# A change to a kernel

A Trainium2 kernel in raw Bass. Each change is traced through the code before it is run; then its result is given, and at the end why.

## The inputs

From the reference program:

~~~python
kernel_name = 'mk_gnn_preln_d2_gnn_r16_a24de4'
~~~

The reference program's inputs, by name, type and shape:

~~~text
x: float32 [6250, 256]
src: int32 [100000]
dst: int32 [100000]
L0_gnn_W0_self: float32 [256, 256]
L0_gnn_W0_neigh: float32 [256, 256]
L0_gnn_b0: float32 [256]
L0_gnn_W1_self: float32 [256, 256]
L0_gnn_W1_neigh: float32 [256, 256]
L0_gnn_b1: float32 [256]
L0_gnn_W2_self: float32 [256, 256]
L0_gnn_W2_neigh: float32 [256, 256]
L0_gnn_b2: float32 [256]
L1_gnn_Wq: float32 [256, 256]
L1_gnn_bq: float32 [256]
L1_gnn_Wk: float32 [256, 256]
L1_gnn_bk: float32 [256]
L1_gnn_Wv: float32 [256, 256]
L1_gnn_bv: float32 [256]
L1_gnn_Wo: float32 [256, 256]
L1_gnn_bo: float32 [256]
L1_gnn_W1: float32 [256, 512]
L1_gnn_b1: float32 [512]
L1_gnn_W2: float32 [512, 256]
L1_gnn_b2: float32 [256]
L1_gnn_bn1_g: float32 [256]
L1_gnn_bn1_b: float32 [256]
L1_gnn_bn2_g: float32 [256]
L1_gnn_bn2_b: float32 [256]
~~~

## The kernel

This version passes the check below. Parts that the changes do not touch are left out, as marked.

~~~python
from contextlib import ExitStack
import concourse.bass as bass
from concourse import mybir
P = 128
ALU = mybir.AluOpType
ACT = mybir.ActivationFunctionType
AX = mybir.AxisListType
F32 = mybir.dt.float32
BF16 = mybir.dt.bfloat16
I32 = mybir.dt.int32
BIG = 1.0e30
EPS = 1e-5
SLOPE = 0.2
HEADS = 8
BJ = 4
BE = P * BJ
SLOTS = 7
AHEAD = 4
CHUNKS = 14
def gnn_kernel(nc, x, src, dst, sage_w, sage_b, Wq, bq, Wk, bk, Wv, bv, Wo, bo, W1, b1, W2, b2,
               bn1_g, bn1_b, bn2_g, bn2_b, out):
    N, D = x.shape
    E = src.shape[0]
    DF = W1.shape[1]
    C = D // HEADS
    KD, KF = D // P, DF // P
    NT = -(-N // P)
    NP = NT * P
    NL = N - (NT - 1) * P
    NB = -(-E // BE)
    EP = NB * BE
    VS = D + HEADS
    AUX = 2 * HEADS + 1
    CB = NB // CHUNKS
    CE = CB * BE
    CP = CHUNKS * HEADS
    COLS = NB * BJ
    BT = 4
    BN = BT * P
    BATCHES = NT // BT
    GO = 7
    ROUNDS = NB // SLOTS
    assert NB % SLOTS == 0 and NB % CHUNKS == 0 and KD == 2 and CP <= P
# ... lines 44 to 50 stand in the diff
    vs_table = dram("vs_table", (NP, VS))
    v_edges = dram("v_edges", (NB, P, BJ * D))
    dst_ext = dram("dst_ext", (1, EP + 2), I32)
    src_ext = dram("src_ext", (1, EP), I32)
    with ExitStack() as ctx:
        def sb(name, shape, dt=F32):
            return ctx.enter_context(nc.sbuf_tensor(name, shape, dt))
        def ps(name, shape):
            return ctx.enter_context(nc.psum_tensor(name, shape, F32))
        def sem(name):
            return ctx.enter_context(nc.semaphore(name))
        hN_words, ring_words = NT * D, SLOTS * BJ * VS
        T = CE + 2
        arena_words = 4 * T + T // 2 + 2 * COLS * HEADS
        arena = sb("arena", [P, arena_words])
        o_late = 2 * T
        h_nodes = arena[:, 0:hN_words].rearrange("p (t d) -> p t d", d=D)
        o_ring = hN_words
        ring = arena[:, o_ring:o_ring + ring_words].rearrange("p (s w) -> p s w", w=VS)
        o_w = o_ring + ring_words
        w_sage = arena[:, o_w:o_w + 3 * 2 * KD * D].rearrange("p (l k d) -> p l k d", l=3, k=2 * KD)
        o_q = o_w + 3 * 2 * KD * D
        w_qkv = arena[:, o_q:o_q + KD * 3 * D].rearrange("p (k d) -> p k d", k=KD)
        x_rows_o = o_q + KD * 3 * D
        dst_b = arena[:, 0:SLOTS * BE].bitcast(I32).rearrange("p (s e) -> p s e", e=BE)
        alpha_t = arena[0:CP, 0:CE]
        fwd_t = arena[0:CP, T:T + CE]
        bwd_t = arena[0:CP, 2 * T:2 * T + CE]
        dst_t = arena[0:CP, 3 * T:4 * T].bitcast(I32)
        keep_t = arena[0:CP, 4 * T:4 * T + T // 2].bitcast(BF16)
        alpha_k = arena[:, T:T + COLS * HEADS].rearrange("p (k q) -> p k q", q=CP)
        max_e = arena[:, 2 * T:2 * T + COLS * HEADS].rearrange("p (k h) -> p k h", h=HEADS)
        o_se = 4 * T + T // 2
        s_src = arena[:, o_se:o_se + COLS * HEADS].rearrange("p (k h) -> p k h", h=HEADS)
        s_dst = arena[:, o_se + COLS * HEADS:o_se + 2 * COLS * HEADS].rearrange("p (k h) -> p k h", h=HEADS)
        aux_e = arena[:, 0:COLS * AUX].rearrange("p (k a) -> p k a", a=AUX)
        assert COLS * AUX <= 2 * T and x_rows_o + 7 * D <= o_se and ring_words <= 2 * COLS * HEADS
        h_cols = arena[:, o_late:o_late + hN_words].rearrange("p (t f n) -> p t f n", f=KD, n=P)
        v_ring = arena[:, o_se:o_se + SLOTS * BJ * (D + AUX)].rearrange("p (s w) -> p s w", w=D + AUX)
        o_f1 = o_late + hN_words
        f1 = arena[:, o_f1:o_f1 + 2 * KF * BN].rearrange("p (i m n) -> p i m n", i=2, m=KF)
        sums = arena[:, COLS * AUX:COLS * AUX + D + AUX]
        assert o_f1 + 2 * KF * BN <= o_se and COLS * AUX + D + AUX <= o_late
        o_late_w = o_se + SLOTS * BJ * (D + AUX)
        w_o = arena[:, o_late_w:o_late_w + KD * D].rearrange("p (k d) -> p k d", k=KD)
        w_1 = arena[:, o_late_w + KD * D:o_late_w + KD * (D + DF)].rearrange("p (k d) -> p k d", k=KD)
        w_2 = arena[:, o_late_w + KD * (D + DF):o_late_w + KD * (D + DF) + KF * D].rearrange("p (k d) -> p k d", k=KF)
        assert o_late_w + KD * (D + DF) + KF * D <= arena_words
        b_sage = sb("b_sage", [1, 3, D])
        b_qkv = arena[:, x_rows_o:x_rows_o + 3 * D]
        hln = arena[:, x_rows_o + 3 * D:x_rows_o + 4 * D]
        lhs_q = arena[:, x_rows_o + 4 * D:x_rows_o + 5 * D].rearrange("p (k n) -> p k n", n=P)
        cols = sb("cols", [P, 5 * KD + KF + KD])
        ident = sb("ident", [P, P])
# ... lines 105 to 110 left out
        zero_r = sb("zero_r", [P, D + AUX], BF16)
        ones_row = sb("ones_row", [1, P])
        src_e = sb("src_e", [P, COLS + SLOTS * BJ], I32)
        dst_i = sb("dst_i", [P, COLS], I32)
        dst_e = sb("dst_e", [P, COLS])
        idx = sb("idx", [P, 2, SLOTS * BJ], I32)
        onehot = sb("onehot", [P, BJ, P])
# ... lines 118 to 125 stand in the diff
        qk = sb("qk", [P, 2 * D])
        vs_tile = sb("vs_tile", [P, VS])
        small = sb("small", [P, 64])
        bn6 = sb("bn6", [P, KD, NT, 6])
        bn2 = sb("bn2", [P, NT, 2])
        rstd = sb("rstd", [P, NT])
        shift = sb("shift", [P, NT])
        crow = tiles3[0:1, 0:6 * CP].rearrange("a (k q) -> a k q", k=6)
        ccol = sb("ccol", [P, 8])
        banks = ps("banks", [P, 8, 512])
        agg, dense, dense2, aux_ps = (banks[:, i, :] for i in (0, 2, 3, 4))
        tp, tp_q = (banks[:, i, :].rearrange("p (k n) -> p k n", n=P) for i in (1, 5))
        qk_ps = banks[:, 6, :]
# ... lines 139 to 143 left out
        def col(name, k):
            return cols[:, col_of[name][0] + k:col_of[name][0] + k + 1]
        const_in = sem("const_in")
        ext_in = sem("ext_in")
        edges_in = sem("edges_in")
        pads_made = sem("pads_made")
        passed = sem("passed")
# ... lines 151 to 157 stand in the diff
                eng.wait_ge(semaphore, value)
        def first_and_rest(eng, n, body):
            body(0)
            with eng.Fori(1, n) as t:
                body(t)
        def pipeline(eng, n, depth, step):
            for t in range(depth):
                step(t)
            with eng.Fori(depth, n) as t:
# ... lines 167 to 169 left out
        def there(t):
            return not isinstance(t, int) or 0 <= t < NT
# ... lines 172 to 178 left out
        for i, (w, b) in enumerate(((Wq, bq), (Wk, bk), (Wv, bv))):
            setup_dmas.append((w_qkv[:, :, i * D:(i + 1) * D], w.rearrange("(k p) n -> p k n", p=P)))
            setup_dmas.append((b_qkv[:, i * D:(i + 1) * D], b.rearrange("(a d) -> a d", a=1).broadcast_to([P, D])))
        for name, (at, k, v) in col_of.items():
            for i in range(k):
                setup_dmas.append((cols[:, at + i:at + i + 1], v[i * P:(i + 1) * P].rearrange("(p a) -> p a", a=1)))
        CONSTS = 16 * len(setup_dmas)
        def setup_sync(sp):
            sp.dma_start(dst_ext[0:1, 1:1 + E].rearrange("a (r c) -> (a r) c", r=32),
# ... lines 188 to 210 stand in the diff
            pool.iota(node_id[:], [[P, NT]], 0, 1, allow_small_or_imprecise_dtypes=True).then_inc(consts_made, 1)
            pool.memset(zero_l[:], 0.0).then_inc(consts_made, 1)
            pool.memset(zero_r[:], 0.0).then_inc(consts_made, 1)
# ... lines 214 to 225 stand in the diff
                step[0] += 1
# ... lines 227 to 300 stand in the diff
                     turned=NT, lhs_made=NT, out_done=NT, h_made=NT, stored=16 * NT, landed=16 * BJ * ROUNDS)
        W = {n: sem(n) for n in TOTAL if n != "landed"}
        landed = [sem(f"landed{s}") for s in range(SLOTS)]
        x_in = sem("x_in")
        x1_stats = sem("x1_stats")
        def since(name, w, v):
            return v + w * TOTAL[name]
        def gathers(pool, w, table, width, may_fill):
            IR = SLOTS * BJ
            def stage_indices(first, half):
                pool.tensor_copy(idx[:, half, :], src_e[:, bass.ds(first, IR)]).then_inc(W["staged"], 1)
# ... lines 312 to 314 left out
            def rounds(i2):
                for half in range(2):
                    i = i2 * 2 + half
                    pool.wait_ge(W["staged"], since("staged", w, i + 1))
                    for s in range(SLOTS):
                        may_fill(i, s)
                        apart(pool)
                        for j in range(BJ):
                            k = s * BJ + j
                            pool.indirect_dma_start(ring[:, k, 0:width], None, table,
                                                    bass.IndirectOffsetOnAxis(idx[:, half, k:k + 1], 0)).then_inc(landed[s], 16)
                    stage_indices((i + 1) * IR, 1 - half)
            first_and_rest(pool, ROUNDS // 2, rounds)
        def pairs_of(eng, i):
            return eng.value_load(need[0:1, bass.ds(i, 1)], min_val=0, max_val=BJ * (NB + NT + 1))
        def relay(sp, w):
            sp.sem_inc(W["slots_free"], AHEAD)
            with sp.Fori(0, ROUNDS) as i:
                for s in range(SLOTS):
                    sp.wait_ge(W["onehot_used"], since("onehot_used", w, pairs_of(sp, i * SLOTS + s + AHEAD)))
# ... lines 335 to 337 left out
        def span(eng, t):
            b0 = eng.value_load(tile_block[0:1, bass.ds(t, 1)], min_val=0, max_val=NB - 1)
            b1 = eng.value_load(tile_block[0:1, bass.ds(t + 1, 1)], min_val=0, max_val=NB - 1)
            return b0, b1
        def base_and_span(dve, w, t):
            b0, b1 = span(dve, t)
            if w > 0 or not isinstance(t, int) or t > 0:
                dve.wait_ge(W["onehot_made"], since("onehot_made", w, (b0 + t) * BJ))
            dve.tensor_scalar(iota_t[:], iota_n[:], tile_base[:, bass.ds(t, 1)], None, ALU.add).then_inc(W["base_moved"], 1)
            return b0, b1
        def onehots(dve, w, t, b0, b1, behind_first=None):
            dve.wait_ge(W["base_moved"], since("base_moved", min(w, 3), t + 1))
            apart(dve)
            def of_block(b):
                for j in range(BJ):
                    dve.wait_ge(W["onehot_used"], since("onehot_used", w, (b + t) * BJ + j + 1))
                    dve.tensor_scalar(onehot[:, j, :], iota_t[:], dst_e[:, bass.ds(b * BJ + j, 1)], None,
                                      ALU.is_equal).then_inc(W["onehot_made"], 1)
            if behind_first is None:
                with dve.Fori(b0, b1 + 1) as b:
                    of_block(b)
            else:
                of_block(b0)
                behind_first()
                with dve.If(b0 < b1):
# ... lines 363 to 370 stand in the diff
        def sage_sync(sp, l):
# ... lines 372 to 380 stand in the diff
                b0, b1 = span(pe, t)
                wait(pe, W["mean_made"], since("mean_made", l, t))
                pe.matmul(agg[:, 0:D + 1], zero_l[:], zero_r[:, 0:D + 1], start=True, stop=False)
                with pe.Fori(b0, b1 + 1) as b:
                    pe.wait_ge(W["rows_ready"], since("rows_ready", l, b + 1))
                    for j in range(BJ):
                        pe.wait_ge(W["onehot_made"], since("onehot_made", l, (b + t) * BJ + j + 1))
                        pe.matmul(agg[:, 0:D + 1], onehot[:, j, :], ring[:, (b % SLOTS) * BJ + j, 0:D + 1],
                                  start=False, stop=False).then_inc(W["onehot_used"], 1)
                pe.matmul(agg[:, 0:D + 1], zero_l[:], zero_r[:, 0:D + 1], start=False, stop=True).then_inc(W["agg_done"], 1)
            def turn(t):
                wait(pe, W["lhs_made"], since("lhs_made", l, t))
                pe.wait_ge(W["self_made"], since("self_made", l, t + 1))
                for k in range(KD):
                    pe.transpose(tp[:, KD + k, :], h_self[:, k * P:(k + 1) * P], ident[:])
                pe.wait_ge(W["mean_made"], since("mean_made", l, t + 1))
                for k in range(KD):
                    last = pe.transpose(tp[:, k, :], mean[:, k * P:(k + 1) * P], ident[:])
                last.then_inc(W["turned"], 1)
            def products(t):
                wait(pe, W["h_made"], since("h_made", l, t))
                pe.matmul(dense[:, 0:D], ones_row[:], b_sage[0:1, l, :], start=True, stop=False)
# ... lines 403 to 425 left out
        def sage_vector(dve, l):
            def means(t):
                dve.wait_ge(W["agg_done"], since("agg_done", l, t + 1))
                dve.tensor_scalar(small[:, 0:1], agg[:, D:D + 1], 1.0, None, ALU.max).then_inc(W["deg"], 1)
                dve.wait_ge(W["deg"], since("deg", l, 2 * t + 1))
                dve.reciprocal(small[:, 1:2], small[:, 0:1]).then_inc(W["deg"], 1)
                dve.wait_ge(W["deg"], since("deg", l, 2 * t + 2))
                wait(dve, W["turned"], since("turned", l, t))
                dve.tensor_scalar(mean[:], agg[:, 0:D], small[:, 1:2], None, ALU.mult).then_inc(W["mean_made"], 1)
            def residual(t):
                dve.wait_ge(x_in, 16 * t + 16)
                dve.wait_ge(W["out_done"], since("out_done", l, t + 1))
                dve.tensor_tensor(h_nodes[:, t, :], dense[:, 0:D], x_tile[:], ALU.add).then_inc(W["h_made"], 1)
                dve.wait_ge(W["h_made"], since("h_made", l, t + 1))
                apart(dve)
                dve.bn_stats(stats6, h_nodes[:, t, :]).then_inc(x1_stats, 1)
                dve.wait_ge(x1_stats, 2 * t + 1)
                apart(dve)
                dve.bn_aggr(mean_var, stats6).then_inc(x1_stats, 1)
                dve.wait_ge(x1_stats, 2 * t + 2)
                dve.tensor_scalar(var_eps, mean_var[:, 1:2], EPS, None, ALU.add).then_inc(Q["var"], 1)
# ... lines 447 to 466 left out
        def sage_scalar(act, l):
            to = (tables[l + 1].rearrange("(t p) d -> t p d", p=P) if l < 2 else x1_dram)
            def own_rows(t):
                wait(act, W["turned"], since("turned", l, t))
                act.activation(h_self[:], h_nodes[:, t, :], ACT.Copy).then_inc(W["self_made"], 1)
# ... lines 472 to 475 left out
            def store(t):
                act.wait_ge(W["h_made"], since("h_made", l, t + 1))
                act.dma_start(to[t], h_nodes[:, t, :]).then_inc(W["stored"], 16)
            def step(t):
                own_rows(t)
                take_turned(t)
                act.wait_ge(W["out_done"], since("out_done", l, t + 1))
                apart(act)
                act.activation(h_nodes[:, t, :], dense[:, 0:D], ACT.Relu).then_inc(W["h_made"], 1)
# ... lines 485 to 491 stand in the diff
            def last_layer_step(t):
                if there(t - 6):
                    values_out_scalar(act, t - 6)
                if there(t - 1):
                    own_rows(t - 1)
                if there(t - 4):
                    norm_scalar(act, t - 4)
# ... lines 499 to 512 left out
        Q = {n: sem(f"q_{n}") for n in ("var", "sqrt", "fold", "h_made", "turned", "lhs_made", "out_done",
                                        "taken", "step", "s_made", "hln_out", "vs_out")}
        stats6, mean_var, var_eps, root, scale1, shift1 = (
            small[:, a:b] for a, b in ((40, 46), (46, 48), (48, 49), (49, 50), (50, 51), (51, 52)))
        def norm_fold_vector(dve, t):
# ... lines 518 to 520 left out
            dve.reciprocal(scale1, root).then_inc(Q["fold"], 1)
            dve.wait_ge(Q["fold"], 2 * t + 1)
            dve.scalar_tensor_tensor(shift1, mean_var[:, 0:1], -1.0, scale1, ALU.mult, ALU.mult).then_inc(Q["fold"], 1)
            dve.wait_ge(Q["fold"], 2 * t + 2)
            apart(dve)
        def norm_scalar(act, t):
            wait(act, Q["turned"], t)
            wait(act, Q["hln_out"], 16 * t)
            act.wait_ge(Q["fold"], 2 * t + 2)
            apart(act)
            act.activation(hln, h_nodes[:, t, :], ACT.Relu, bias=shift1, scale=scale1).then_inc(Q["h_made"], 1)
            act.wait_ge(Q["h_made"], t + 1)
            act.dma_start(hln_dram[t], hln).then_inc(Q["hln_out"], 16)
        def turn_normed_tensor(pe, t):
            pe.wait_ge(Q["h_made"], t + 1)
            wait(pe, Q["lhs_made"], t)
            for k in range(KD):
                last = pe.transpose(tp_q[:, k, :], hln[:, k * P:(k + 1) * P], ident[:])
# ... lines 539 to 556 left out
        def project_vector(dve, t):
            dve.wait_ge(Q["out_done"], t + 1)
            dve.tensor_tensor(qk[:], qk_ps, b_qkv[:, 0:2 * D], ALU.add).then_inc(Q["step"], 1)
            wait(dve, Q["vs_out"], 16 * t)
            dve.tensor_tensor(vs_tile[:, 0:D], dense2[:, 0:D], b_qkv[:, 2 * D:3 * D], ALU.add).then_inc(Q["taken"], 1)
            dve.wait_ge(Q["step"], t * 4 + 1)
            dve.tensor_tensor(qk[:, 0:D], qk[:, 0:D], qk[:, D:2 * D], ALU.mult).then_inc(Q["step"], 1)
            dve.wait_ge(Q["step"], t * 4 + 2)
            dve.tensor_reduce(small[:, 8:8 + HEADS], qk[:, 0:D].rearrange("p (h c) -> p h c", h=HEADS), AX.X,
                              ALU.add).then_inc(Q["step"], 1)
            dve.wait_ge(Q["step"], t * 4 + 3)
            dve.tensor_scalar(s_node[:, t, :], small[:, 8:8 + HEADS], float(C) ** -0.5, None, ALU.mult).then_inc(Q["step"], 1)
# ... lines 569 to 571 left out
        A = {n: sem(f"a_{n}") for n in ("s_taken", "zeroed", "sd_added",
                                        "node_made", "dst_ready")}
        a_stored = [sem(f"a_stored{s}") for s in range(SLOTS)]
        sp_in = [sem(f"sp_in{s}") for s in range(SLOTS)]
        VS_DONE = 16 * NT
        def gather_values_gpsimd(pool):
            pool.wait_ge(Q["vs_out"], VS_DONE)
            def may_fill(i, s):
                wait(pool, a_stored[s], i * 16)
                pool.wait_ge(A["s_taken"], i * SLOTS + s + 1)
            gathers(pool, 3, vs_table, VS, may_fill)
        dst_loaded, scan_step = sem("dst_loaded"), sem("scan_step")
        same, ends = ccol[0:CP, 3:4], (ccol[0:CP, 6:7], ccol[0:CP, 7:8])
        def scan_marks_sync(sp):
# ... lines 586 to 588 left out
            sp.wait_ge(W["stored"], since("stored", 2, 16 * NT))
            for c in range(CHUNKS):
                sp.dma_start(dst_t[c * HEADS:(c + 1) * HEADS, 0:T],
                             dst_ext[0:1, c * CE:c * CE + T].broadcast_to([HEADS, T])).then_inc(dst_loaded, 16)
            sp.dma_start(dst_i[:].rearrange("p (b j) -> p b j", j=BJ),
                         dst_ext[0:1, 0:EP].rearrange("a (b p j) -> (a p) b j", p=P, j=BJ)).then_inc(dst_loaded, 16)
        def scan_marks_vector(dve):
            def link(step, ins):
                ins.then_inc(scan_step, 1)
                dve.wait_ge(scan_step, step)
# ... lines 599 to 605 left out
        def gather_values_sync(sp):
            def one_round(i):
                for s in range(SLOTS):
                    b = i * SLOTS + s
                    sp.wait_ge(W["onehot_used"], since("onehot_used", 3, pairs_of(sp, b)))
                    sp.dma_start(dst_b[:, s, :], dst_ext[0:1, bass.ds(b * BE + 1, BE)].broadcast_to([P, BE])).then_inc(sp_in[s], 16)
# ... lines 612 to 615 left out
            sp.wait_ge(sp_in[SLOTS - 1], ROUNDS * 16)
            sp.sem_inc(A["dst_ready"], 1)
        def gather_values_scalar(act):
            act.sem_inc(A["s_taken"], SLOTS)
# ... lines 620 to 626 left out
        def gather_values_vector(dve):
# ... lines 628 to 630 left out
            with dve.Fori(0, NT) as t:
                b0, b1 = span(dve, t)
                dve.tensor_copy(small[:, 16:17], node_id[:, bass.ds(t, 1)]).then_inc(A["node_made"], 1)
# ... lines 634 to 640 left out
                def add(b):
                    dve.wait_ge(W["onehot_used"], since("onehot_used", 3, (b + t) * BJ + 2 * BJ))
                    at_b = s_dst[:, bass.ds(b * BJ, BJ), :].rearrange("p k h -> p (k h)")
                    dve.tensor_tensor(at_b, at_b, aux_ps[:, 0:BJ * HEADS], ALU.add).then_inc(A["sd_added"], 1)
# ... lines 645 to 663 left out
        B = {n: sem(f"b_{n}") for n in ("step", "turned", "taken", "alpha", "scan", "row", "rowps",
# ... lines 665 to 668 left out
        def softmax_tensor(pe):
# ... lines 670 to 676 left out
            for d in range(2):
# ... lines 678 to 682 left out
                pe.matmul(dense2[0:CP, 0:1], crow[0:1, 5, :], ones_row[0:1, 0:1], start=True, stop=True).then_inc(B["colps"], 1)
# ... lines 684 to 690 left out
        def softmax_scalar(act):
# ... lines 692 to 695 left out
            for g in range(BG):
                act.wait_ge(B["back"], g + 1)
                to = max_e.rearrange("p (c k) h -> p k c h", c=CHUNKS)[:, g * BJ:(g + 1) * BJ]
                act.activation(to, turn_bank(g)[:, :, 0:CP].rearrange("p j (c h) -> p j c h", h=HEADS), ACT.Copy).then_inc(B["back_taken"], 1)
# ... lines 700 to 703 left out
        def softmax_vector(dve):
            steps = [0]
            def link(ins):
                steps[0] += 1
                ins.then_inc(B["step"], 1)
                dve.wait_ge(B["step"], steps[0])
            dve.wait_ge(A["sd_added"], NB + NT)
            dve.wait_ge(A["s_taken"], SLOTS + NB)
# ... lines 712 to 720 left out
            for d in range(2):
# ... lines 722 to 730 left out
                dve.tensor_tensor(ccol[0:CP, 1:2], in_edge, same, ALU.add).then_inc(B["scan"], 1)
# ... lines 732 to 736 left out
                to, of = (slice(1, CP), slice(0, CP - 1)) if d == 0 else (slice(0, CP - 1), slice(1, CP))
# ... lines 738 to 753 left out
            dve.tensor_tensor(own, own, aux_e[:, :, 2 * HEADS:AUX].broadcast_to([P, COLS, HEADS]),
                              ALU.mult).then_inc(B["aux_made"], 1)
        C2 = {n: sem(f"c_{n}") for n in ("aux_there", "rows_ready", "agg_done", "agg_taken", "step", "attn_made", "v_in", "hln_in",
                                         "turned", "lhs_made", "out_done", "h_made", "stats")}
        late_in = sem("late_in")
        def weigh_sync(sp):
            sp.wait_ge(B["exps"], 2)
            for to, of in ((w_o, Wo), (w_1, W1), (w_2, W2)):
                sp.dma_start(to, of.rearrange("(k p) n -> p k n", p=P)).then_inc(late_in, 16)
# ... lines 763 to 768 left out
        def weigh_gpsimd(pool):
            pool.wait_ge(B["aux_made"], 1)
            with pool.Fori(0, ROUNDS) as i:
                for s in range(SLOTS):
# ... lines 773 to 778 left out
                    pool.tensor_tensor(v, v, w.broadcast_to([P, BJ, HEADS, C]), ALU.mult).then_inc(C2["rows_ready"], 1)
# ... lines 780 to 813 left out
        def weigh_vector(dve):
# ... lines 815 to 821 left out
            def attention(t):
                dve.wait_ge(C2["agg_taken"], t + 1)
                dve.tensor_scalar(own, sums[:, D + HEADS:D + 2 * HEADS], sums[:, D + 2 * HEADS:D + AUX], 1.0,
                                  ALU.subtract, ALU.add).then_inc(step, 1)
                dve.wait_ge(step, t * STEPS + 1)
                dve.tensor_tensor(den, sums[:, D:D + HEADS], own, ALU.add).then_inc(step, 1)
                dve.wait_ge(C2["v_in"], 16 * t + 16)
                dve.tensor_tensor(heads(x_tile[:]), heads(x_tile[:]), spread(own), ALU.mult).then_inc(step, 1)
                dve.wait_ge(step, t * STEPS + 2)
                dve.reciprocal(den, den).then_inc(step, 1)
                dve.wait_ge(step, t * STEPS + 4)
                dve.tensor_tensor(x_tile[:], x_tile[:], sums[:, 0:D], ALU.add).then_inc(step, 1)
                dve.wait_ge(step, t * STEPS + 5)
                wait(dve, C2["turned"], t)
                dve.tensor_tensor(heads(mean[:]), heads(x_tile[:]), spread(den), ALU.mult).then_inc(C2["attn_made"], 1)
# ... lines 837 to 847 left out
        def tile_stats(dve, t, done):
            nodes = NL if isinstance(t, int) and t == NT - 1 else P
            for f in range(KD):
                dve.bn_stats(bn6[:, f, t, :], h_cols[:, t, f, 0:nodes]).then_inc(done, 1)
        def weigh_scalar(act):
            def step(t):
                if there(t):
                    wait(act, C2["attn_made"], t)
                    act.dma_start(x_tile[:], vs_table.rearrange("(t p) d -> t p d", p=P)[t, :, 0:D]).then_inc(C2["v_in"], 16)
# ... lines 857 to 863 left out
                if there(t - 2):
                    act.wait_ge(C2["out_done"], t - 1)
                    apart(act)
                    for f in range(KD):
                        act.activation(h_cols[:, t - 2, f, :], dense[:, f * P:(f + 1) * P], ACT.Identity,
                                       bias=col("bo", f)).then_inc(C2["h_made"], 1)
            pipeline(act, NT, 2, step)
        F = {n: sem(f"f_{n}") for n in ("step", "var", "root", "hb_made", "f1_done", "f1_taken", "z_done", "z_made",
                                        "stats2", "x1_in", "zs_made", "turned", "o_made", "o_out")}
        scale, bias, var = (lambda f, i=i: small[:, 32 + 8 * f + i:33 + 8 * f + i] for i in (3, 4, 2))
        FOLD_STEPS = 5 * KD
        def fold_norm(dve, w, gname, bname):
            n = w * FOLD_STEPS
            for f in range(KD):
                mv = small[:, 32 + 8 * f:34 + 8 * f]
                dve.bn_aggr(mv, bn6[:, f, :, :].rearrange("p t s -> p (t s)")).then_inc(F["step"], 1)
                n += 1
                dve.wait_ge(F["step"], n)
                dve.tensor_scalar(var(f), mv[:, 1:2], EPS, None, ALU.add).then_inc(F["var"], 1)
# ... lines 883 to 891 left out
        def roots(act, w):
            act.wait_ge(F["var"], KD * (w + 1))
            for f in range(KD):
                act.activation(var(f), var(f), ACT.Sqrt).then_inc(F["root"], 1)
# ... lines 896 to 903 left out
        def feed_forward_vector(dve):
            dve.wait_ge(C2["stats"], KD * NT)
            fold_norm(dve, 0, "g1", "b1n")
            def norm(i):
                for f in range(KD):
                    dve.tensor_scalar(batch(i, f), batch(i, f), scale(f), bias(f), ALU.mult, ALU.add).then_inc(F["hb_made"], 1)
# ... lines 910 to 912 left out
            def residual(i):
                for f in range(KD):
                    dve.wait_ge(F["z_done"], i * KD + f + 1)
                    apart(dve)
                    dve.scalar_tensor_tensor(batch(i, f), tiles_of(banks[:, 4 + f, :], i), col("b2", f), batch(i, f),
                                             ALU.add, ALU.add).then_inc(F["z_made"], 1)
# ... lines 919 to 928 left out
            dve.sem_inc(F["step"], 1)
            dve.wait_ge(F["x1_in"], 16 * NT // GO)
            for g in range(NT // GO):
                dve.wait_ge(F["turned"], g + 1)
                x1_g = h_nodes[:, g * GO:(g + 1) * GO, :].rearrange("p t d -> p (t d)")
                dve.tensor_tensor(x1_g, x1_g, turned_bank(g)[:, 0:GO * D], ALU.add).then_inc(F["o_made"], 1)
        def turned_bank(g):
            return banks[:, g % 2 * 4:g % 2 * 4 + 4, :].rearrange("p k n -> p (k n)")
        def feed_forward_tensor(pe):
            def first(i, half):
                for m in range(KF):
                    wait(pe, F["f1_taken"], KF * (i - 1) + m + 1)
                    for k in range(KD):
                        if m == 0:
                            pe.wait_ge(F["hb_made"], i * KD + k + 1)
                        last = pe.matmul(banks[:, m, 0:nodes_of(i)], w_1[:, k, m * P:(m + 1) * P], batch(i, k),
                                         start=k == 0, stop=k == KD - 1)
                    last.then_inc(F["f1_done"], 1)
            def second(i, half):
                for f in range(KD):
                    wait(pe, F["z_made"], KD * (i - 1) + f + 1)
                    for m in range(KF):
                        if f == 0:
                            pe.wait_ge(F["f1_taken"], i * KF + m + 1)
                        last = pe.matmul(banks[:, 4 + f, 0:nodes_of(i)], w_2[:, m, f * P:(f + 1) * P],
                                         f1[:, half, m, 0:nodes_of(i)], start=m == 0, stop=m == KF - 1)
                    last.then_inc(F["z_done"], 1)
            def two(i2):
                for half in range(2):
                    i = i2 * 2 + half
                    first(i, half)
                    if not (isinstance(i, int) and i == 0):
# ... lines 961 to 965 left out
            for g in range(NT // GO):
# ... lines 967 to 971 left out
                for t in range(GO):
                    for f in range(KD):
                        at = t * D + f * P
                        last = pe.transpose(turned_bank(g)[:, at:at + P], h_cols[:, g * GO + t, f, :], ident[:])
                last.then_inc(F["turned"], 1)
        def feed_forward_scalar(act):
            roots(act, 0)
            def take(i, half):
                for m in range(KF):
# ... lines 981 to 983 left out
                    act.activation(f1[:, half, m, 0:nodes_of(i)], banks[:, m, 0:nodes_of(i)], ACT.Relu,
                                   bias=col("b1", m)).then_inc(F["f1_taken"], 1)
# ... lines 986 to 992 left out
            for g in range(NT // GO):
                for f in range(KD):
                    of = h_cols[:, g * GO:(g + 1) * GO, f, :]
                    act.activation(of, of, ACT.Identity, bias=bias(f), scale=scale(f)).then_inc(F["zs_made"], 1)
        def feed_forward_sync(sp):
            sp.wait_ge(C2["rows_ready"], NB)
            sp.wait_ge(C2["aux_there"], NB)
            for g in range(NT // GO):
                gs = slice(g * GO, (g + 1) * GO)
                sp.dma_start(h_nodes[:, gs, :], x1_dram.rearrange("t p d -> p t d")[:, gs, :]).then_inc(F["x1_in"], 16)
            out_t = out[0:(NT - 1) * P, :].rearrange("(t p) d -> p t d", p=P)
            for g in range(NT // GO):
                sp.wait_ge(F["o_made"], g + 1)
                g1 = min((g + 1) * GO, NT - 1)
                sp.dma_start(out_t[:, g * GO:g1, :], h_nodes[:, g * GO:g1, :]).then_inc(F["o_out"], 16)
            sp.dma_start(out[(NT - 1) * P:N, :], h_nodes[0:NL, NT - 1, :]).then_inc(F["o_out"], 16)
            sp.wait_ge(F["o_out"], 16 * (NT // GO + 1))
# ... lines 1010 to 1016 stand in the diff
            gather_values_sync(sp)
            weigh_sync(sp)
# ... lines 1019 to 1025 stand in the diff
            gather_values_scalar(act)
            softmax_scalar(act)
            weigh_scalar(act)
            feed_forward_scalar(act)
        @block.vector
# ... lines 1031 to 1036 stand in the diff
            gather_values_vector(dve)
            softmax_vector(dve)
            weigh_vector(dve)
            feed_forward_vector(dve)
        @block.tensor
        def _(pe):
            for l in range(3):
# ... lines 1044 to 1076 left out
~~~

## The check

Each version is built for the chip and then run in the instruction-level simulator with its race detector on. The run must end, and the outputs must be finite and agree with the reference within bounds. A version can fail by a data race, a semaphore race, a deadlock, NaN or inf, wrong values, a read of memory that it has not written, or a refusal by the build. The simulator fills memory that was never written with NaN and refuses most reads of bytes that still belong to an earlier tile.

## Change 1, to the kernel above

~~~diff
--- before.py
+++ after.py
@@ -44,7 +44,6 @@
     assert NT % GO == 0 and BATCHES % 2 == 0 and NT - BATCHES * BT == 1
     def dram(name, shape, dt=F32):
         return nc.dram_tensor(name, shape, dt, kind="Internal").ap()
-    x_pad = dram("x_pad", (NT, P, D))
     tables = [dram(f"h_table{i}", (NP, D)) for i in range(3)]
     x1_dram = dram("x1_dram", (NT, P, D))
     hln_dram = dram("hln_dram", (NT, P, D))
@@ -118,8 +117,12 @@
         s_node = sb("s_node", [P, NT, HEADS])
         tile_block = sb("tile_block", [1, NT + 1], I32)
         need = sb("need", [1, NB + SLOTS], I32)
-        n_row = NT + 1 + NB + SLOTS
-        row_f = arena[0:1, hN_words - n_row:hN_words]
+        NI = NB + SLOTS
+        blocks_c = arena[:, o_se:o_se + NI]
+        cmp_c = arena[:, o_se + NI:o_se + 2 * NI]
+        starts_c, count_c, ones_c = (arena[:, o_se + 2 * NI + i:o_se + 2 * NI + i + 1] for i in range(3))
+        need_f = arena[0:1, o_se + 3 * NI:o_se + 4 * NI]
+        pads = arena[0:1, o_se + 4 * NI:o_se + 4 * NI + 3 * BE].bitcast(I32).rearrange("a (i e) -> a i e", e=BE)
         tiles3 = sb("tiles3", [P, 3 * D])
         mean, h_self, x_tile = (tiles3[:, i * D:(i + 1) * D] for i in range(3))
         lhs = sb("lhs", [P, 2 * KD, P])
@@ -151,7 +154,7 @@
         consts_made = sem("consts_made")
         ident_made = sem("ident_made")
         walk_made = sem("walk_made")
-        WALK = 9
+        walk_turned = sem("walk_turned")
         block = ctx.enter_context(nc.Block())
         def wait(eng, semaphore, value):
             if not isinstance(value, int) or value > 0:
@@ -188,23 +191,23 @@
                          dst.rearrange("(r c) -> r c", r=32)).then_inc(ext_in, 16)
             sp.dma_start(src_ext[0:1, 0:E].rearrange("a (r c) -> (a r) c", r=32),
                          src.rearrange("(r c) -> r c", r=32)).then_inc(ext_in, 16)
+            norm_x_sync(sp)
             sp.wait_ge(pads_made, 3)
-            sp.dma_start(dst_ext[0:1, 0:1], dst_b[0:1, 1, 0:1]).then_inc(ext_in, 16)
-            sp.dma_start(dst_ext[0:1, 1 + EP:2 + EP], dst_b[0:1, 1, 0:1]).then_inc(ext_in, 16)
-            sp.dma_start(dst_ext[0:1, 1 + E:1 + EP], dst_b[0:1, 0, 0:EP - E]).then_inc(ext_in, 16)
-            sp.dma_start(src_ext[0:1, E:EP], dst_b[0:1, 2, 0:EP - E]).then_inc(ext_in, 16)
+            sp.dma_start(dst_ext[0:1, 0:1], pads[:, 1, 0:1]).then_inc(ext_in, 16)
+            sp.dma_start(dst_ext[0:1, 1 + EP:2 + EP], pads[:, 1, 0:1]).then_inc(ext_in, 16)
+            sp.dma_start(dst_ext[0:1, 1 + E:1 + EP], pads[:, 0, 0:EP - E]).then_inc(ext_in, 16)
+            sp.dma_start(src_ext[0:1, E:EP], pads[:, 2, 0:EP - E]).then_inc(ext_in, 16)
             sp.wait_ge(ext_in, 16 * 6)
             sp.dma_start(dst_i[:].rearrange("p (b j) -> p b j", j=BJ),
                          dst_ext[0:1, 1:1 + EP].rearrange("a (b p j) -> (a p) b j", p=P, j=BJ)).then_inc(edges_in, 16)
             sp.dma_start(src_e[:, 0:COLS].rearrange("p (b j) -> p b j", j=BJ),
                          src_ext[0:1, :].rearrange("a (b p j) -> (a p) b j", p=P, j=BJ)).then_inc(edges_in, 16)
-        def setup_scalar(act):
             for to, of in setup_dmas:
-                act.dma_start(to, of).then_inc(const_in, 16)
+                sp.dma_start(to, of).then_inc(const_in, 16)
         def setup_gpsimd(pool):
-            pool.memset(dst_b[0:1, 0, :], NP).then_inc(pads_made, 1)
-            pool.memset(dst_b[0:1, 1, :], -1).then_inc(pads_made, 1)
-            pool.memset(dst_b[0:1, 2, :], 0).then_inc(pads_made, 1)
+            pool.memset(pads[:, 0, :], NP).then_inc(pads_made, 1)
+            pool.memset(pads[:, 1, :], -1).then_inc(pads_made, 1)
+            pool.memset(pads[:, 2, :], 0).then_inc(pads_made, 1)
             pool.iota(iota_n[:], [[1, P]], 0, 0, allow_small_or_imprecise_dtypes=True).then_inc(consts_made, 1)
             pool.iota(part[:], [[0, 1]], 0, 1, allow_small_or_imprecise_dtypes=True).then_inc(consts_made, 1)
             pool.iota(tile_base[:], [[P, NT]], 0, 0, allow_small_or_imprecise_dtypes=True).then_inc(consts_made, 1)
@@ -214,12 +217,15 @@
             pool.memset(src_e[:, COLS:], 0).then_inc(consts_made, 1)
             pool.memset(ones_row[:], 1.0).then_inc(consts_made, 1)
             pool.memset(ring[:, :, D:D + 1], 1.0).then_inc(consts_made, 1)
-            pool.iota(row_f[0:1, 0:NT + 1], [[P, NT + 1]], 0, 0, allow_small_or_imprecise_dtypes=True).then_inc(consts_made, 1)
-            pool.iota(row_f[0:1, NT + 1:], [[1, NB + SLOTS]], -SLOTS, 0, allow_small_or_imprecise_dtypes=True).then_inc(consts_made, 1)
-        NCONST = 11
+            pool.memset(ones_c, 1.0).then_inc(consts_made, 1)
+            pool.iota(starts_c, [[0, 1]], 0, P, allow_small_or_imprecise_dtypes=True).then_inc(consts_made, 1)
+            pool.iota(blocks_c, [[1, NI]], -SLOTS, 0, allow_small_or_imprecise_dtypes=True).then_inc(consts_made, 1)
+        NCONST = 12
         def setup_vector(dve):
             dve.wait_ge(consts_made, NCONST)
             dve.tensor_scalar(ident[:], iota_n[:], part[:, 0:1], None, ALU.is_equal).then_inc(ident_made, 1)
+        def walk_tables_vector(dve):
+            TC = NT + 1
             dve.wait_ge(edges_in, 32)
             step = [0]
             def link(ins):
@@ -227,74 +233,83 @@
                 ins.then_inc(walk_made, 1)
                 dve.wait_ge(walk_made, step[0])
             link(dve.tensor_copy(dst_e[:], dst_i[:]))
-            cmp = arena[0:1, 0:(NT + 1) * NB].rearrange("a (t b) -> a t b", b=NB)
-            firsts = dst_e[0:1, 0:COLS:BJ].rearrange("a (o b) -> a o b", o=1).broadcast_to([1, NT + 1, NB])
-            starts = row_f[0:1, 0:NT + 1].rearrange("a (t o) -> a t o", o=1).broadcast_to([1, NT + 1, NB])
-            link(dve.tensor_tensor(cmp, firsts, starts, ALU.is_lt))
-            cnt = small[0:1, 0:NT + 1]
-            link(dve.tensor_reduce(cnt, cmp, AX.X, ALU.add))
-            link(dve.tensor_scalar(cnt, cnt, -1.0, 0.0, ALU.add, ALU.max))
-            link(dve.tensor_copy(tile_block[:], cnt))
-            NI = NB + SLOTS
-            cmp2 = arena[0:1, 0:NI * NT].rearrange("a (b t) -> a b t", t=NT)
-            blocks_row = row_f[0:1, NT + 1:]
-            b_b = blocks_row.rearrange("a (b o) -> a b o", o=1).broadcast_to([1, NI, NT])
-            t_b = cnt[0:1, 0:NT].rearrange("a (o t) -> a o t", o=1).broadcast_to([1, NI, NT])
-            link(dve.tensor_tensor(cmp2, t_b, b_b, ALU.is_le))
-            cnt2 = arena[0:1, NI * NT:NI * NT + NI]
-            link(dve.tensor_reduce(cnt2, cmp2, AX.X, ALU.add))
-            link(dve.tensor_tensor(cnt2, cnt2, blocks_row, ALU.add))
-            link(dve.tensor_scalar(cnt2, cnt2, float(BJ), float(BJ), ALU.mult, ALU.add))
-            assert step[0] == WALK
-            dve.tensor_scalar(need[:], cnt2, float(BJ), None, ALU.max).then_inc(walk_made, 1)
-        WALKED = WALK + 1
-        ln_loaded = sem("ln_loaded")
+            dve.wait_ge(walk_turned, 1)
+            link(dve.tensor_scalar(cmp_c[0:TC, 0:NB], banks[0:TC, 7, 0:NB], starts_c[0:TC], None, ALU.is_lt))
+            link(dve.tensor_reduce(count_c[0:TC], cmp_c[0:TC, 0:NB], AX.X, ALU.add))
+            link(dve.tensor_scalar(count_c[0:TC], count_c[0:TC], -1.0, 0.0, ALU.add, ALU.max))
+            link(dve.tensor_scalar(cmp_c[0:NT], blocks_c[0:NT], count_c[0:NT], None, ALU.is_ge))
+            dve.wait_ge(walk_turned, 2)
+            link(dve.tensor_copy(tile_block[:], banks[0:1, 6, 0:TC]))
+            dve.wait_ge(walk_turned, 3)
+            link(dve.tensor_tensor(need_f, banks[0:1, 5, 0:NI], blocks_c[0:1], ALU.add))
+            link(dve.tensor_scalar(need_f, need_f, float(BJ), float(BJ), ALU.mult, ALU.add))
+            assert step[0] == WALKED - 1
+            dve.tensor_scalar(need[:], need_f, float(BJ), None, ALU.max).then_inc(walk_made, 1)
+        WALKED = 9
+        def walk_tables_tensor(pe):
+            TC = NT + 1
+            pe.wait_ge(consts_made, NCONST)
+            pe.wait_ge(ident_made, 1)
+            pe.wait_ge(walk_made, 1)
+            pe.matmul(banks[0:TC, 7, 0:NB], ones_row[0:1, 0:TC], dst_e[0:1, 0:COLS:BJ], start=True, stop=True).then_inc(walk_turned, 1)
+            pe.wait_ge(walk_made, 4)
+            pe.matmul(banks[0:1, 6, 0:TC], count_c[0:TC], ident[0:TC, 0:TC], start=True, stop=True).then_inc(walk_turned, 1)
+            pe.wait_ge(walk_made, 5)
+            pe.matmul(banks[0:1, 5, 0:NI], ones_c[0:NT], cmp_c[0:NT], start=True, stop=True).then_inc(walk_turned, 1)
+        ln_groups = [(t, min(t + 12, NT - 1)) for t in range(0, NT - 1, 12)]
+        ln_groups[-1] = (ln_groups[-1][0], NT)
+        ln_in = [sem(f"ln_in{g}") for g in range(len(ln_groups))]
         ln_stats = sem("ln_stats")
         ln_aggr = sem("ln_aggr")
         ln_var = sem("ln_var")
         ln_sqrt = sem("ln_sqrt")
         ln_fold = sem("ln_fold")
         ln_done = sem("ln_done")
-        x_padded = sem("x_padded")
         pad_zero = sem("pad_zero")
         stored0 = sem("stored0")
-        G = 7
+        x_tiles = x[0:(NT - 1) * P, :].rearrange("(t p) d -> p t d", p=P)
         def norm_x_sync(sp):
-            sp.wait_ge(walk_made, WALKED)
-            xt = x[0:(NT - 1) * P, :].rearrange("(t p) d -> p t d", p=P)
-            for g in range(0, NT - 1, 12):
-                sp.dma_start(h_nodes[:, g:g + 12, :], xt[:, g:g + 12, :]).then_inc(ln_loaded, 16)
+            for g, (t0, t1) in enumerate(ln_groups):
+                t1 = min(t1, NT - 1)
+                sp.dma_start(h_nodes[:, t0:t1, :], x_tiles[:, t0:t1, :]).then_inc(ln_in[g], 16)
             sp.wait_ge(pad_zero, 1)
-            sp.dma_start(h_nodes[0:NL, NT - 1, :], x[(NT - 1) * P:N, :]).then_inc(ln_loaded, 16)
-            sp.wait_ge(ln_loaded, 16 * ((NT - 1) // 12 + 1))
-            sp.dma_start(x_pad.rearrange("t p d -> p t d"), h_nodes[:, :, :]).then_inc(x_padded, 16)
-        def rstd_and_shift(dve, var_sem, sqrt_sem, fold_sem):
-            dve.tensor_scalar(rstd[:], bn2[:, :, 1], EPS, None, ALU.add).then_inc(var_sem, 1)
-            dve.wait_ge(sqrt_sem, 1)
-            dve.reciprocal(rstd[:], rstd[:]).then_inc(fold_sem, 1)
-            dve.wait_ge(fold_sem, 1)
-            dve.scalar_tensor_tensor(shift[:], bn2[:, :, 0], -1.0, rstd[:], ALU.mult, ALU.mult).then_inc(fold_sem, 1)
+            sp.dma_start(h_nodes[0:NL, NT - 1, :], x[(NT - 1) * P:N, :]).then_inc(ln_in[-1], 16)
         def norm_x_vector(dve):
-            dve.wait_ge(walk_made, WALKED)
             dve.memset(h_nodes[:, NT - 1, :], 0.0).then_inc(pad_zero, 1)
-            dve.wait_ge(ln_loaded, 16 * ((NT - 1) // 12 + 1))
-            with dve.Fori(0, NT) as t:
-                dve.bn_stats(bn6[:, 0, t, :], h_nodes[:, t, :]).then_inc(ln_stats, 1)
-            dve.wait_ge(ln_stats, NT)
-            for t in range(NT):
-                dve.bn_aggr(bn2[:, t, :], bn6[:, 0, t, :]).then_inc(ln_aggr, 1)
-            dve.wait_ge(ln_aggr, NT)
-            rstd_and_shift(dve, ln_var, ln_sqrt, ln_fold)
+            def fold(g):
+                t0, t1 = ln_groups[g]
+                dve.wait_ge(ln_sqrt, g + 1)
+                dve.reciprocal(rstd[:, t0:t1], rstd[:, t0:t1]).then_inc(ln_fold, 1)
+                dve.wait_ge(ln_fold, 2 * g + 1)
+                dve.scalar_tensor_tensor(shift[:, t0:t1], bn2[:, t0:t1, 0], -1.0, rstd[:, t0:t1],
+                                         ALU.mult, ALU.mult).then_inc(ln_fold, 1)
+            for g, (t0, t1) in enumerate(ln_groups):
+                dve.wait_ge(ln_in[g], 32 if t1 == NT else 16)
+                for t in range(t0, t1):
+                    dve.bn_stats(bn6[:, 0, t, :], h_nodes[:, t, :]).then_inc(ln_stats, 1)
+                dve.wait_ge(ln_stats, t1)
+                for t in range(t0, t1):
+                    dve.bn_aggr(bn2[:, t, :], bn6[:, 0, t, :]).then_inc(ln_aggr, 1)
+                dve.wait_ge(ln_aggr, t1)
+                dve.tensor_scalar(rstd[:, t0:t1], bn2[:, t0:t1, 1], EPS, None, ALU.add).then_inc(ln_var, 1)
+                if g:
+                    fold(g - 1)
+            fold(len(ln_groups) - 1)
         def norm_x_scalar(act):
-            act.wait_ge(ln_var, 1)
-            act.activation(rstd[:], rstd[:], ACT.Sqrt).then_inc(ln_sqrt, 1)
-            act.wait_ge(ln_fold, 2)
-            act.wait_ge(x_padded, 16)
-            with act.Fori(0, NT) as t:
-                act.activation(h_nodes[:, t, :], h_nodes[:, t, :], ACT.Relu,
-                               bias=shift[:, bass.ds(t, 1)], scale=rstd[:, bass.ds(t, 1)]).then_inc(ln_done, 1)
-                act.wait_ge(ln_done, t + 1)
-                act.dma_start(tables[0].rearrange("(t p) d -> t p d", p=P)[t], h_nodes[:, t, :]).then_inc(stored0, 16)
+            rows = tables[0].rearrange("(t p) d -> p t d", p=P)
+            for g in range(len(ln_groups) + 1):
+                if g < len(ln_groups):
+                    t0, t1 = ln_groups[g]
+                    act.wait_ge(ln_var, g + 1)
+                    act.activation(rstd[:, t0:t1], rstd[:, t0:t1], ACT.Sqrt).then_inc(ln_sqrt, 1)
+                if g:
+                    t0, t1 = ln_groups[g - 1]
+                    act.wait_ge(ln_fold, 2 * g)
+                    for t in range(t0, t1):
+                        act.activation(h_nodes[:, t, :], h_nodes[:, t, :], ACT.Relu, bias=shift[:, t:t + 1],
+                                       scale=rstd[:, t:t + 1]).then_inc(ln_done, 1)
+                    act.wait_ge(ln_done, t1)
+                    act.dma_start(rows[:, t0:t1, :], h_nodes[:, t0:t1, :]).then_inc(stored0, 16)
         PAIRS = NB + NT - 1
         TOTAL = dict(staged=ROUNDS + 1, slots_free=AHEAD + NB, rows_ready=NB, onehot_used=BJ * PAIRS,
                      onehot_made=BJ * PAIRS, base_moved=NT, agg_done=NT, deg=2 * NT, mean_made=NT, self_made=NT,
@@ -363,8 +378,9 @@
                     with dve.Fori(b0 + 1, b1 + 1) as b:
                         of_block(b)
         def sage_gpsimd(pool, l):
-            pool.wait_ge(*((stored0, 16 * NT) if l == 0 else (W["stored"], l * TOTAL["stored"])))
+            pool.wait_ge(*((stored0, 16 * len(ln_groups)) if l == 0 else (W["stored"], l * TOTAL["stored"])))
             pool.wait_ge(consts_made, NCONST)
+            pool.wait_ge(edges_in, 32)
             def may_fill(i, s):
                 pool.wait_ge(W["slots_free"], since("slots_free", l, i * SLOTS + s + 1))
             gathers(pool, l, tables[l], D, may_fill)
@@ -372,9 +388,8 @@
             relay(sp, l)
         def sage_tensor(pe, l):
             if l == 0:
+                walk_tables_tensor(pe)
                 pe.wait_ge(walk_made, WALKED)
-                pe.wait_ge(ident_made, 1)
-                pe.wait_ge(consts_made, NCONST)
                 pe.wait_ge(const_in, CONSTS)
                 pe.sem_inc(W["onehot_used"], BJ)
             def sums(t):
@@ -485,7 +500,10 @@
                 store(t)
             def x_load(t):
                 wait(act, W["h_made"], since("h_made", l, t))
-                act.dma_start(x_tile[:], x_pad[t]).then_inc(x_in, 16)
+                if isinstance(t, int) and t == NT - 1:
+                    act.dma_start(x_tile[0:NL, :], x[(NT - 1) * P:N, :]).then_inc(x_in, 16)
+                else:
+                    act.dma_start(x_tile[:], x[0:(NT - 1) * P, :].rearrange("(t p) d -> t p d", p=P)[t]).then_inc(x_in, 16)
             def root_of(t):
                 act.wait_ge(Q["var"], t + 1)
                 act.activation(root, var_eps, ACT.Sqrt).then_inc(Q["sqrt"], 1)
@@ -1010,7 +1028,7 @@
         @block.sync
         def _(sp):
             setup_sync(sp)
-            norm_x_sync(sp)
+            sp.wait_ge(walk_made, WALKED)
             for l in range(3):
                 sage_sync(sp, l)
             scan_marks_sync(sp)
@@ -1019,7 +1037,6 @@
             feed_forward_sync(sp)
         @block.scalar
         def _(act):
-            setup_scalar(act)
             norm_x_scalar(act)
             for l in range(3):
                 sage_scalar(act, l)
@@ -1031,6 +1048,7 @@
         def _(dve):
             setup_vector(dve)
             norm_x_vector(dve)
+            walk_tables_vector(dve)
             for l in range(3):
                 sage_vector(dve, l)
             scan_marks_vector(dve)
~~~

### Trace

1. Hunks in order.
- `x_pad` is removed from DRAM.
- `row_f` is replaced by `blocks_c`, `cmp_c`, `starts_c`, `count_c`, `ones_c`, `need_f` and `pads`, all in `arena` from `o_se`.
- `WALK` gives way to a semaphore `walk_turned`.
- `setup_sync` calls `norm_x_sync`, uses `pads` and takes over the `setup_dmas`; `setup_scalar` goes.
- `setup_gpsimd` fills the new columns, `NCONST` 11 to 12.
- The walk tables move to `walk_tables_vector` and `walk_tables_tensor` (banks 7, 6, 5).
- The first norm is cut into `ln_groups` with `ln_in[g]`.
- `sage_gpsimd` waits on `stored0` at a new count and on `edges_in`.
- `sage_tensor` calls the walk and drops two waits.
- `x_load` reads `x` directly.
- The block bodies are reordered.

2. Sizes. `NT % 7 == 0` and NT = 8m+1 fit NT = 49, with hN_words = 49*256 = 12544. The ring has 28*264 = 7392 words, so `o_w` = 19936, `o_q` = 23008, `x_rows_o` = 24544, and `x_rows_o + 7*D` = 26336, asserted at most `o_se`. NB is a multiple of 14; NB = 196 gives T = 7170, `o_se` = 32265 and arena_words = 44809. NI = 203, so the new area ends at 32265+812+1536 = 34613, inside the arena. `starts_c`, `count_c`, `ones_c` take columns 2*NI to 2*NI+2, below `need_f` at 3*NI. No new SBUF tensor is made.

3. Does the new area overlap something live? `h_nodes`, ring, weights, `b_qkv`, `hln` and `lhs_q` all end by 26336. The aliases `s_src`, `s_dst` and `v_ring` belong to phases after the SAGE layers, which follow `walk_made` 9. The old pads lay inside `h_nodes` (`dst_b` starts at 0); the new ones do not, so loading x before the pads are stored is safe.

4. Constants count: `iota_n`, `part`, `tile_base`, `node_id`, `zero_l`, `zero_r`, `src_e` tail, `ones_row` and ring ones are 9, plus `ones_c`, `starts_c`, `blocks_c` = 12. This equals `NCONST`. `starts_c` gets 128*p per partition; `blocks_c` gets b-7 on every partition.

5. Can the setup queues lock? SP issues two extension DMAs, four x loads, then `sp.wait_ge(pad_zero, 1)`. DVE gives that after `consts_made` 12, from Pool, which waits for nothing. SP then needs `pads_made` 3 (Pool) and `ext_in` 96: 2+4 DMAs give 96. It loads edges and constants and only then waits for `walk_made`. DVE's norm needs ACT, whose queue now starts with the norm. No cycle here.

6. Groups: (0,12), (12,24), (24,36), (36,49). Group 3 receives `h_nodes[:, 36:48]` and the last tile, and waits for 32, the full count of both. The Trainium skill warns that an intermediate value of a shared DMA semaphore proves nothing; 32 is not intermediate. The zero rows of tile 48 come from DVE's memset, signalled through `pad_zero` before the DMA behind that wait.

7. Norm handshake by hand. g=0: DVE stats to 12, aggr to 12, var 1; ACT takes the root, sqrt 1. g=1: DVE var 2 first, then `fold(0)` waits sqrt 1 and makes fold 1, 2. ACT at g=1 waits var 2, roots columns 12..23, then fold 2, and normalises tiles 0..11. Last: `fold(3)` waits sqrt 4 and gives fold 8; ACT at g=4 waits 8. Could ACT wait on a var that DVE holds behind a fold? var g+1 precedes fold(g-1), so no. The same-engine read-after-write pairs have waits: `ln_stats`, `ln_aggr`, `ln_fold` 2g+1. ACT overwrites a tile only after fold, hence after its stats.

8. Stores: one DMA per group after `ln_done` reaches t1 gives `stored0` = 64 = 16*4, which Pool awaits. The layer-0 overwrite of `h_nodes` by ACT waits for `out_done`, which lies behind gathers that followed this 64. Pool used to receive the edge order through the walk; the added `edges_in` 32 covers `src_e`.

9. The walk. DVE step 1 copies `dst_e`. PE waits constants, ident and 1, and writes bank 7 `[0:50, 0:196]`, 784 bytes in one 2 KiB bank, with K = 1: every partition receives the blocks' first destinations. DVE step 2 `is_lt` against `starts_c`, 3 reduces, 4 subtracts 1 and clamps: the old cnt, one tile per partition. Step 5 overwrites `cmp_c[0:49]` with block >= count, the old `t_b <= b_b`. Step 3's read is linked before it.

10. PE at 4 multiplies `count_c[0:50]` by the 50x50 identity into bank 6: a row of counts. At 5 it multiplies `ones_c[0:49]` by `cmp_c[0:49]` into bank 5: 203 sums, the old cnt2. DVE steps 6 copy, 7 add, 8 scale, 9 max into `need`. `WALKED - 1` = 8 at the assertion. `cmp_c` columns 196..202 are written in step 5 before PE reads them.

11. Can `walk_turned` 2 be met by the wrong increment? All three are PE matmuls; the Trainium skill's TensorE page says matmuls complete in program order, so 2 implies the second. PE may write bank 5 while DVE reads bank 6; the PSUM page allows different banks. No operand takes two PSUM inputs, and outputs fit one bank. Counts and node numbers are small integers, carried through products with 1 or 0.

12. Removed waits. `sage_tensor` dropped `ident_made` and `consts_made`, but `walk_tables_tensor` performs both on the same queue. SP waits 9 before reading `need`; PE waits 9 before `tile_block`; DVE linked step 6 before its own loads. `const_in` retains its counter although SP issues the DMAs.

13. `x_load`. For the last tile only NL rows are loaded, so rows NL.. of `x_tile` hold tile 47's data: written, finite. Do these reach a result? The output stores `h_nodes[0:NL, NT - 1, :]`, `tile_stats` takes NL columns, padded edges have source 0 and destination NP. The stale rows stay in padding nodes.

14. Is t an integer for tile 48? `pipeline` loops up to n with a register. With a lag of 1 or more the last tile falls in an unrolled tail; with lag 0 the else branch would index tile 48 of 48. The call of `x_load` (499 to 512) and the tail of `pipeline` (167 to 169) are left out. The printed calls in that step have lags 6, 1 and 4, and those lags need an integer tail past n. The printed lines show no lag 0 for it.

15. Forecast. The counts agree, the walk computes the former values, and the pads no longer share `h_nodes`. The riskiest new access is the final-tile load in `x_load`, closed as far as printed by `isinstance(t, int) and t == NT - 1` together with the lagged steps; next is the group-3 normalisation, closed by the wait for 32. The version is expected to pass, with the unseen call site as the remaining risk.

Verdict before the run: it passes the check (chance of passing: 80 in 100).

### Result

The version passed the check.

## Why change 1 passed

A near version failed with a data race:

~~~text
RaceCondition: Single-core race (core 0)
READ(src_e) without proper synchronization with prior op WRITE(src_e) that updates edges_in to 32, but this READ only waited on edges_in >= 0. The prior op is SDMA packets on HWDGE queue of SP (qSPDynamicHW) engines 0,1,2,3,4,5,6,7,8,9,10,11,12,13,14,15 (#12 on engine 0).
Prior Instruction I-67 :  SP DMACopy out=[dt.int32@src_e_set:[[812, 128], [4, 196], [1, 4]]] in=[dt.int32@src_ext_set:[[4, 128], [512, 196], [1, 4]]] queue=qSPDynamicHW mode=Copy oob_is_err=True cce_op=AluOpType.bypass single_packet=False ant_dge_precooked=True  update:S[edges_in]+=16
[cut]
~~~

From that version to this one:

~~~diff
--- before.py
+++ after.py
@@ -381,4 +381,5 @@
             pool.wait_ge(*((stored0, 16 * len(ln_groups)) if l == 0 else (W["stored"], l * TOTAL["stored"])))
             pool.wait_ge(consts_made, NCONST)
+            pool.wait_ge(edges_in, 32)
             def may_fill(i, s):
                 pool.wait_ge(W["slots_free"], since("slots_free", l, i * SLOTS + s + 1))
~~~

The easiest place to break was Pool's first read of `src_e`. Before the change, `norm_x_sync` and `norm_x_vector` each began by waiting on `walk_made` at `WALKED`, and the walk itself began with `dve.wait_ge(edges_in, 32)`. Pool's wait on `stored0` therefore also implied that the edge loads had landed.

The change runs the norm first. SP issues the edge DMAs after `norm_x_sync(sp)`, and nothing between the x loads and the four `stored0` stores depends on them. `stored0` at 64 now says nothing about `src_e`. `consts_made` covers only Pool's own fills, among them the tail `src_e[:, COLS:]`.

The line that restores the order is `pool.wait_ge(edges_in, 32)`. Two DMAs increment that semaphore, so 32 is its full count.

The near version differs by this line alone. Its message names the write as I-67, SP's DMA into `src_e` that brings `edges_in` to 32, and a read that "only waited on edges_in >= 0". The reader is cut from the message; it is likely the first `pool.tensor_copy(idx[:, half, :], src_e[...])`. Staging inside a round comes after `may_fill`, whose `slots_free` SP raises only after `walk_made` 9.

The rule, that a wait for the writing DMA's full count orders a read after it, comes from the message and from the Trainium skill's DMA page.

The trace in hindsight. The forecast was right. Step 8 decided it: "the added `edges_in` 32 covers `src_e`" is the order whose absence the near run reports. Its closing step ranked the tile-48 load and group 3 as riskier and did not return to this wait. Recounted, the numbers hold: 12 constants, 96 for `ext_in`, 64 for `stored0`, 8 for the last fold, 9 walk steps, end word 34613. The message confirms NB = 196 and COLS + 28 = 812. Step 14 rested on left-out lines, the call of `x_load` and the tail of `pipeline`; the pass settles in the simulator that the final tile loads properly. Nothing was run on a chip.

To carry over. When a setup phase is moved ahead of a wait it used to follow, list every later reader that got its DMA order only through that chain, and check that each now waits for the DMA's full count, on the DMA's own semaphore, as Pool does here for `src_e`, or through another engine that has waited for it.
